# A change to a kernel

A Trainium2 kernel in raw Bass. Each change is traced through the code before it is run; then its result is given, and at the end why.

## The inputs

From the reference program:

~~~python
kernel_name = 'mk_seq_postln_d2_jaxref_r8_17a64d'
~~~

The reference program's inputs, by name, type and shape:

~~~text
L0_attn_x: float32 [8, 512, 128]
L0_attn_Wk: float32 [128, 128]
L0_attn_Wq: float32 [128, 128]
L0_attn_Wv: float32 [128, 128]
L0_attn_Wo: float32 [128, 128]
L0_attn_bo: float32 [128]
L0_attn_kln_g: float32 [8]
L0_attn_kln_b: float32 [8]
L0_attn_qln_g: float32 [8]
L0_attn_qln_b: float32 [8]
L0_ffn_gamma_x: float32 [128]
L0_ffn_gamma_slot: float32 [128]
L0_ffn_slot_embeds: float32 [8, 64, 128]
L0_ffn_w1: float32 [128, 512]
L0_ffn_w2: float32 [512, 128]
L1_attn_Wq: float32 [128, 128]
L1_attn_Wk: float32 [128, 128]
L1_attn_Wv: float32 [128, 128]
L1_attn_Wb: float32 [128, 16]
L1_attn_Wo: float32 [128, 128]
L1_attn_ln1: float32 [128]
L1_attn_ln2: float32 [128]
L1_attn_Wg: float32 [128, 512]
L1_attn_Wu: float32 [128, 512]
L1_attn_Wd: float32 [512, 128]
L1_ffn_w1_w: float32 [512, 128]
L1_ffn_w1_s: float32 [512]
L1_ffn_w2_w: float32 [512, 128]
L1_ffn_w2_s: float32 [512]
L1_ffn_h1_w: float32 [512, 512]
L1_ffn_h1_s: float32 [512]
L1_ffn_h2_w: float32 [512, 512]
L1_ffn_h2_s: float32 [512]
L1_ffn_w3_w: float32 [128, 512]
L1_ffn_w3_s: float32 [128]
~~~

## The kernel

This version passes the check below. Parts that the changes do not touch are left out, as marked.

~~~python
from contextlib import ExitStack
import numpy as np
import concourse.bass as bass
from concourse import mybir
F32 = mybir.dt.float32
F32R = mybir.dt.float32r
BF16 = mybir.dt.bfloat16
I32 = mybir.dt.int32
ALU = mybir.AluOpType
ACT = mybir.ActivationFunctionType
X = mybir.AxisListType.X
P = 128
B, S, D = 8, 512, 128
NT = S // P
NH, HD = 16, 8
NG = NH // 4
# ... lines 17 to 26 left out
QUARTER = NC // 4
# ... lines 28 to 38 left out
CREDIT = 1
# ... lines 40 to 43 left out
        self.engine = dict(uses)
# ... lines 45 to 50 left out
    def bank(self, use):
        return self.banks[self.order.index(use) % len(self.banks)]
    def filled(self, use, i):
        return i * len(self.order) + self.order.index(use) + 1
    def emptied(self, use, i):
        return i * self.total[self.engine[use]] + self.ordinal[use]
# ... lines 57 to 70 left out
    def bank(self, use):
        return self.place[use]
    def wait_free(self, pe, use, now, before):
        k = [u for _, u in self.seq].index(use)
        for part, index in ((self.seq[:k], now), (self.seq, before)):
# ... lines 76 to 81 left out
        self.eng, self.sem, self.base, self.n, self.first, self.per = eng, done, i * per, 0, first, per
# ... lines 83 to 92 left out
    def step(self, ins):
        self.mark(ins)
        self.complete()
    def end(self, name):
        assert self.n == self.per, (name, self.n, self.per)
def build(nc, A, out, taps=None):
    ctx = ExitStack()
    with ctx:
        def sb(name, shape, dt=F32):
            return ctx.enter_context(nc.sbuf_tensor(name, shape, dt))
        def sem(name):
            return ctx.enter_context(nc.semaphore(name))
        ps = ctx.enter_context(nc.psum_tensor("ps", [P, 8, 512], F32))
        q_rep = nc.dram_tensor("q_rep", (NH, 4, HD, S), F32, kind="Internal").ap()
        k_rep = nc.dram_tensor("k_rep", (NH, 4, HD, S), F32, kind="Internal").ap()
# ... lines 108 to 113 left out
        ident = sb("ident", [P, P])
        ident_b = sb("ident_b", [P, P], BF16)
        mask_qk = sb("mask_qk", [P, P], BF16)
        w_qkv = sb("w_qkv", [P, 3 * D])
        w_out = sb("w_out", [P, D])
        bias_o = sb("bias_o", [P, D])
        qk_gb = sb("qk_gb", [P, 4])
        slot_T = sb("slot_T", [P, N])
        gamma_x = sb("gamma_x", [P, 1])
        gamma_s = sb("gamma_s", [P, 1])
# ... lines 124 to 132 left out
        warm = sb("warm", [P, 1])
        ARENA = 36736
        arena = sb("arena", [P, ARENA])
        qr = sb("qr", [P, NG, S], F32R)
        kr = sb("kr", [P, NG, S], F32R)
        hilo = sb("hilo", [P, 2, 2, S], F32R)
# ... lines 139 to 173 left out
        class Heads:
            def __init__(self, c):
# ... lines 176 to 183 left out
                self.qk = c.take(NC, 10, HD)
# ... lines 185 to 196 left out
        qk = c1.take(NT, 2 * D)
# ... lines 198 to 226 left out
        qk_sq = c1.take(NT, 2 * D)
        qk_n = qk_sq
        heads_sq = qk_sq.rearrange("p t (w d) -> p (t w) d", d=HD)
        qk_T = c1.take(2, S)
# ... lines 231 to 241 left out
        raw_w = c0.take(4, P)
        raw_slot = c0.take(4, P)
# ... lines 244 to 271 left out
        live_u = [ps[:, 6 + k, 0:QUARTER * HD * CH].rearrange("p (c v j) -> p c v j", v=HD, j=CH) for k in range(2)]
        live_w = [ps[:, 6 + k, QUARTER * HD * CH:2 * QUARTER * HD * CH].rearrange("p (c j d) -> p c j d", j=CH, d=HD) for k in range(2)]
# ... lines 274 to 283 left out
        gate = c2.take(2, S)
        up = c2.take(2, S)
        w_s = [c2.take(QUARTER * HD, CH, HD + 1) for _ in range(2)]
        k_u = [c2.take(QUARTER * HD, HD, CH + 1) for _ in range(2)]
        live = [tile[:, :, :, CH].rearrange("p (c v) d -> p c v d", v=HD) for tile in k_u]
        v_neg = [tile[:, :, :, HD].rearrange("p (c v) j -> p c v j", v=HD) for tile in w_s]
# ... lines 290 to 296 stand in the diff
        consts = sem("consts")
        w_ready = sem("w_ready")
        w_taken = sem("w_taken")
        w_final = sem("w_final")
        rep_init = sem("rep_init")
        pool_done, act_done, dve_done = sem("pool_done"), sem("act_done"), sem("dve_done")
# ... lines 303 to 305 left out
        f_ready, f_act, f_dve = sem("f_ready"), sem("f_act"), sem("f_dve")
# ... lines 307 to 311 left out
        qk_squared, qk_normed = sem("qk_squared"), sem("qk_normed")
        split_done, split_stored = sem("split_done"), [sem("q_split_stored"), sem("k_split_stored")]
        rep_loaded = [sem("rep_loaded_low"), sem("rep_loaded_high")]
# ... lines 315 to 346 left out
        setup_pool = sem("setup_pool")
        counted = [g_ready, g_act, tail_done, scan_done, w_placed, v_negated, f_ready, f_act, f_dve, pv_ready, pv_act, v_placed, front_done, x_loaded, x_biased, t_ready, t_act, t_dve, n_ready, n_act, n_dve, moe_done, rec_done, qk_squared, qk_normed, split_done, *split_stored, *rep_loaded, *max_placed, k_ready, k_dve, s_ready, s_taken, p_ready, p_taken, p_causal, x1_ready, xr_ready, top_ready, inv_ready, x2_ready, proj_stored, x2_stored, m_ready, m_act, m_dve, pairs_made, l_squared, l_kb, norms_done, x2_added, h_done, a1_ready, a1_act, a1_dve, a2_ready, a2_act, a2_dve, gated1, gated2, qk_made, qkd_done, om_made, om_summed, ln3_done, ln4_done, hn_done, x3_ready, x4_ready, stored, dve_done, *sc_loaded, pre_loaded, pre_stored, wy_done, *x2_loaded, h_added, h_squared, o_stored, o_loaded, hist_kept, x1_done]
        F = Handoff(f_ready, {"act": f_act, "dve": f_dve}, [],
                    [("xT", "act")] + [(f"qkv{t}", "act") for t in range(NT)]
                    + [("qT", "dve"), ("kT", "dve"), ("nm0", "dve")])
        K = Handoff(k_ready, {"dve": k_dve}, [], [("nm1", "dve")])
        V = Handoff(pv_ready, {"act": pv_act}, [6], [(f"pvT{g}", "act") for g in range(NG)])
        N1 = Handoff(n_ready, {"act": n_act, "dve": n_dve}, [],
                     [(f"pv{g}", "dve") for g in range(NG)] + [("aT", "act"), ("ao", "dve"), ("x1T", "act")])
# ... lines 356 to 371 left out
        turns2 = ([(A2, f"{n}{c}", (2 * c + j) % 4) for c in range(HC) for j, n in enumerate("ab")]
                  + [(A2, "m0", 4), (A2, "m1", 5), (A2, "m2", 0), (A2, "m3", 1), (A1, "wo", 2), (A1, "hT", 3)]
                  + [(A1, f"{n}{c}", (2, 4, 0, 2)[c] + j)
                     for c in range(HC) for j, n in enumerate("gu")]
# ... lines 376 to 386 left out
        p_units = [(g, jt, pr) for g in range(NG) for jt in range(NT) for pr in range(2)]
        p_off = [0, 512, 896, 1152]
        PU = len(p_units) // NG
# ... lines 390 to 400 left out
        pairs = Ring(None, seq, {**{u: 2 * (k % 2) for k, u in enumerate(turns)}, **{u: 6 for u in beside}})
        assert len(turns) % 2 == 0
        shared = [(F, "xT", 7), (T, "L0", 5), (T, "L1", 7), (T, "L2", 4), (F, "qkv0", 5), (XE, beside[0], 7), (F, "qkv1", 4),
                  (F, "qkv2", 5), (XE, beside[1], 7), (F, "qkv3", 4), (T, "L3", 5), (XE, beside[2], 7), (T, "M0", 4),
                  (T, "M1", 5), (XE, beside[3], 7), (T, "M2", 4), (T, "M3", 5)]
        shared += [(hand, use, (7, 5, 4)[k % 3]) for k, (hand, use) in enumerate([
            (K, "nm1"), (T, "cT0"), (T, "cT1"), (F, "qT"), (F, "kT"), (T, "cT2"), (T, "cT3"), (N1, "pv0"), (T, "dT0"),
            (T, "dT1"), (T, "dT2"), (T, "dT3"), (T, "sn"), (N1, "pv1"), (T, "slots"), (N1, "pv2"), (T, "h0"), (N1, "pv3"),
            (T, "h1"), (N1, "aT"), (T, "h2"), (T, "h3"), (G, "x2T"), (N1, "ao"), (G, "c0"), (G, "c1"), (G, "c2"), (G, "c3"),
            (T, "pr"), (T, "mo"), (F, "nm0"), (N1, "x1T")])]
        ring = Ring(None, [(hand, use) for hand, use, _ in shared], {use: bank for _, use, bank in shared})
# ... lines 412 to 417 left out
        def bank_of(R, use, b):
# ... lines 419 to 424 left out
            return ring.bank(use) if use in ring.place else R.bank(use)
# ... lines 426 to 449 left out
        def score_rows(p):
            qc = p.qc.rearrange("p (c j) d -> p c j d", j=CH)
            kc = p.kc.rearrange("p (c j) d -> p c j d", j=CH)
            return [(p.qk[:, :, at:at + r + 1, :], kc[:, :, 0:r + 1, :],
# ... lines 454 to 456 left out
        def _(sp):
            def load(dst, src, loaded=w_loaded, **kw):
                sp.dma_start(dst, src, **kw).then_inc(loaded, 16)
            def load_x(b, first=False):
                if not first:
                    sp.wait_ge(x_biased, CREDIT + b)
                    sp.wait_ge(f_ready, CREDIT + F.filled("xT", b - 1))
# ... lines 464 to 472 stand in the diff
            load(gamma_x[:, :], col("L0_ffn_gamma_x"), w_first)
            load(gamma_s[:, :], col("L0_ffn_gamma_slot"), w_first)
            load(bias_o[:, :], A["L0_attn_bo"].partition_broadcast(P), w_first)
            sp.wait_ge(w_gb, 4 * 16)
            load(qk_gb[:, :], gb_d.rearrange("j h d -> (h d) j"), w_first, allow_slow_non_contiguous=True)
            load(f_s3[:, :], col("L1_ffn_w3_s"))
            for j, n in enumerate(("Wq", "Wk", "Wv")):
                load(w_mix[:, j * D:(j + 1) * D], A[f"L1_attn_{n}"])
            load(w_mix[:, 3 * D:], A["L1_attn_Wb"])
            load(ln12[:, 0:1], col("L1_attn_ln1"))
            load(ln12[:, 1:2], col("L1_attn_ln2"))
            load(e_w1, A["L0_ffn_w1"])
            load(e_w2, A["L0_ffn_w2"].rearrange("(c p) d -> p c d", p=P))
            load(w_o1[:, :], A["L1_attn_Wo"])
            for j, n in enumerate(("w1", "w2", "h1", "h2")):
                load(f_s[:, j, :], A[f"L1_ffn_{n}_s"].rearrange("(c p) -> p c", p=P), allow_slow_non_contiguous=True)
            sp.wait_ge(setup_pool, 4)
            sp.dma_start(q_rep[:, 3, :, :], ones_zeros[:, 0, :]).then_inc(rep_init, 16)
            sp.dma_start(k_rep[:, 3, :, :], ones_zeros[:, 1, :]).then_inc(rep_init, 16)
            sp.wait_ge(rep_init, 32)
            def replicate(b):
                def store_part(j, c, part):
                    sp.dma_start((q_rep, k_rep)[j][:, c, :, :], hilo[:, j, part, :].bitcast(F32)).then_inc(split_stored[j], 16)
                sp.wait_ge(f_dve, CREDIT + F.emptied("qT", b))
                store_part(0, 0, 0)
                store_part(0, 1, 0)
                sp.wait_ge(f_dve, CREDIT + F.emptied("kT", b))
                store_part(1, 0, 0)
                store_part(1, 2, 0)
                sp.wait_ge(split_done, CREDIT + 2 * b + 1)
                store_part(0, 2, 1)
                sp.wait_ge(split_done, CREDIT + 2 * b + 2)
                store_part(1, 1, 1)
            def load_half(b, half):
                if b > 0:
                    sp.wait_ge(p_ready, CREDIT + (b - 1) * len(p_units) + (half + 1) * (len(p_units) // 2))
                for j, dst in enumerate((qr, kr)):
                    sp.wait_ge(split_stored[j], CREDIT + (b + 1) * 48)
                    gs = slice(2 * half, 2 * half + 2)
                    sp.dma_start(dst[:, gs, :].bitcast(F32),
                                 (q_rep, k_rep)[j].rearrange("(g h) c d t -> (h c d) g t", g=NG)[:, gs, :]) \
                        .then_inc(rep_loaded[half], 16)
            def place_maxima(b, h):
                sp.wait_ge((f_dve, k_dve)[h], CREDIT + (F.emptied("nm0", b), K.emptied("nm1", b))[h])
                for g in range(2 * h, 2 * h + 2):
                    rows = slice(4 * NT * (g % 2), 4 * NT * (g % 2) + 4 * NT)
                    sp.dma_start(qr[24:P:32, g, :].bitcast(F32), nm_T[h][rows, :]).then_inc(max_placed[h], 16)
# ... lines 520 to 550 left out
            def turn(b, kept, tail, x):
                place_maxima(b, 1)
                replicate(b + 1)
                load_half(b + 1, 0)
                load_half(b + 1, 1)
                if kept is not None:
                    store_heads(kept)
                if tail is not None:
                    store(tail)
                    store_x2(tail)
                place_maxima(b + 1, 0)
                if x is not None:
# ... lines 563 to 571 stand in the diff
            turn(1, None, None, 3)
            turn(2, None, 0, 4)
            turn(3, None, 1, 5)
            for b in range(4, B - 2):
                turn(b, b - 4, b - 2, b + 2)
            turn(B - 2, B - 6, B - 4, None)
# ... lines 578 to 583 left out
            load(raw_f1, A["L1_ffn_w1_w"].rearrange("(c p) d -> p c d", p=P), raw_loaded)
            load(raw_f2, A["L1_ffn_w2_w"].rearrange("(c p) d -> p c d", p=P), raw_loaded)
            load(raw_w3, A["L1_ffn_w3_w"], raw_loaded)
            load(raw_h1, A["L1_ffn_h1_w"].rearrange("(c p) d -> p c d", p=P), raw_loaded)
# ... lines 588 to 595 left out
            def load_tile(t, h):
                sp.wait_ge(om_made, CREDIT + (t - 1) * 8)
                for half in range(2):
                    rows = slice(half * P // 2, (half + 1) * P // 2)
                    sp.dma_start(sc[h][rows, :], scan_d[t, half * B // 2:(half + 1) * B // 2, :, :].rearrange("b h w -> (b h) w")) \
# ... lines 601 to 618 left out
            def step(t, mlp, done, h):
                if mlp is not None:
                    turn_o(mlp, mlp == 0)
                if 2 <= t + 1 < N2:
                    load_tile(t + 1, 1 - h)
                if done is not None:
                    store_x4(done)
                if mlp is not None and t + 1 < N2:
                    sp.wait_ge(a1_dve, CREDIT + A1.emptied("fo", mlp))
                    load_x2(t + 1, 1 - h)
# ... lines 629 to 638 left out
            keep(B - 2, slice(0, SCW), sc_loaded)
            sp.wait_ge(l_kb, CREDIT + (B - 1) * 5 + 4)
            sp.wait_ge(wy_done, CREDIT + B * DVE_WY)
            keep(B - 1, slice(0, scanned), sc_loaded)
            heads_ready(B - 1)
            keep(B - 1, slice(scanned, SCW), [scores_kept] * 2)
            store_heads(B - 1)
            store_heads(B - 2)
            load(raw_h2, A["L1_ffn_h2_w"].rearrange("(c p) d -> p c d", p=P), last_raw_loaded)
# ... lines 648 to 650 left out
            load(w_g, A["L1_attn_Wg"], late_loaded)
            load(w_u, A["L1_attn_Wu"], late_loaded)
            load(w_d, A["L1_attn_Wd"].rearrange("(c p) d -> p c d", p=P), late_loaded)
# ... lines 654 to 665 left out
        def _(g):
            g.memset(ident[:, :], 0.0).then_inc(setup_pool, 1)
            g.memset(mask_qk[:, :], 0.0).then_inc(setup_pool, 1)
            g.memset(ones_zeros[:, 0, :], 0.0).then_inc(setup_pool, 1)
            g.memset(ones_zeros[:, 1, :], 1.0).then_inc(setup_pool, 1)
            g.wait_ge(setup_pool, 4)
            g.affine_select(out=ident[:, :], in_=ident[:, :], compare_op=ALU.not_equal, fill=1.0,
                            base=0, pattern=[[-1, P]], channel_multiplier=1).then_inc(setup_pool, 1)
            g.affine_select(out=mask_qk[:, :], in_=mask_qk[:, :], compare_op=ALU.is_ge, fill=MASK,
                            base=0, pattern=[[-1, P]], channel_multiplier=1).then_inc(setup_pool, 1)
            g.wait_ge(setup_pool, 6)
            g.tensor_copy(ident_b[:, :], ident[:, :]).then_inc(setup_pool, 1)
            for x in counted:
                g.sem_inc(x, CREDIT)
            g.memset(v_aug, 1.0).then_inc(setup_pool, 1)
            def squares(b):
                g.wait_ge(f_act, CREDIT + F.emptied(f"qkv{NT - 1}", b))
                g.wait_ge(qk_normed, CREDIT + b)
                g.tensor_tensor(qk_sq, qk, qk, ALU.mult).then_inc(qk_squared, 1)
            def low_part(b, j):
                g.wait_ge(f_dve, CREDIT + F.emptied(("qT", "kT")[j], b))
                g.tensor_tensor(hilo[:, j, 1, :], qk_T[:, j, :], hilo[:, j, 0, :].bitcast(F32), ALU.subtract) \
                    .then_inc(split_done, 1)
            def place_v(b):
                g.wait_ge(pv_ready, CREDIT + b * len(V.order))
                g.tensor_tensor(v_aug[:, :, :, 0:HD], v_new.rearrange("p t (h d) -> p t h d", d=HD),
                                v_aug[:, :, :, HD:HD + 1].broadcast_to([P, NT, NH, HD]), ALU.mult).then_inc(v_placed, 1)
# ... lines 693 to 704 left out
            def squares_heads(b, front):
# ... lines 706 to 710 left out
                if front is not None:
                    g.wait_ge(f_ready, CREDIT + F.filled("kT", front))
# ... lines 713 to 740 left out
            def slot(i, moe, front, pre):
                for gg in range(NG):
                    for jt in range(NT):
                        if i is not None:
                            causal(i, gg, jt)
                        if front is not None:
                            if (gg, jt) == (0, 1):
                                squares(front)
                            if (gg, jt) == Q_TURNED:
                                low_part(front, 0)
                            if (gg, jt) == K_TURNED:
                                low_part(front, 1)
                        if pre is not None and (gg, jt) == (2, 1):
                            squares_heads(pre, front)
                if front is not None:
                    place_v(front)
# ... lines 757 to 764 left out
                    score_products(pre)
            def last_slot():
                for gg in range(NG):
                    for jt in range(NT):
                        causal(B - 1, gg, jt)
                        if (gg, jt) == (0, 1):
# ... lines 771 to 781 stand in the diff
            slot(2, 1, 3, None)
            with g.Fori(0, B - 4) as i:
                slot(i + 3, i + 2, i + 4, i)
            last_slot()
            def out_products(t, h, q, x3_first):
                cs = slice(q * QUARTER, (q + 1) * QUARTER)
                half, hs = q // 2, slice(q % 2 * QUARTER, (q % 2 + 1) * QUARTER)
# ... lines 789 to 793 left out
                for r, at in PAIRS:
                    g.tensor_tensor(o_m[half][r][:, hs, :, 0:HD], state[h][:, cs, :, :],
                                    qc[:, cs, r, :].unsqueeze(2).broadcast_to([P, QUARTER, HD, HD]), ALU.mult)
                    last = g.tensor_tensor(o_m[half][r][:, hs, :, HD:HD + r + 1], u_c[h][:, cs, :, 0:r + 1],
# ... lines 798 to 814 left out
            def step(scan, mlp, last, h, ahead=None, gated=0):
                if last is not None:
                    for c in range(gated, HC):
                        gate_ab(last, c)
                if ahead is not None:
                    out_products(scan, h, 0, False)
                if mlp is not None:
                    normalise_h(mlp, 1 - h)
                    for c in range(HC):
                        gate_gu(mlp, c)
                if scan is not None:
                    if ahead is None:
                        out_products(scan, h, 0, False)
                    out_products(scan, h, 1, False)
                    out_products(scan, h, 2, ahead is not None)
                    if ahead is not None:
                        gate_ab(ahead, 0)
                        gate_ab(ahead, 1)
                    out_products(scan, h, 3, True)
# ... lines 834 to 844 left out
        def _(pe):
            def turn_weights(bank, srcs):
                for k, src in enumerate(srcs):
                    last = pe.transpose(ps[:, bank, k * P:(k + 1) * P], src, ident[:, :])
                return last
            def turn_mlp_weights():
                pe.wait_ge(raw_loaded, 4 * 16)
                for j, job in enumerate(s_jobs):
# ... lines 853 to 858 left out
                    turn_weights(j % 4, job).then_inc(w_ready, 1)
                pe.wait_ge(w_taken, len(s_jobs))
            def fill(use, turn):
                ring.wait_free(pe, use, *turn)
                return ps[:, ring.bank(use), :]
            def transposes(use, turn, srcs):
                bank = fill(use, turn)
                for k, src in enumerate(srcs):
                    last = pe.transpose(bank[0:src.shape[1], k * P:(k + 1) * P], src, ident[:, :])
# ... lines 868 to 871 left out
            def project_qkv(b, turn, t):
                pe.wait_ge(f_act, CREDIT + F.emptied("xT", b))
                pe.matmul(fill(f"qkv{t}", turn)[:, 0:3 * D], xT[:, t * P:(t + 1) * P], w_qkv[:, :],
                          start=True, stop=True).then_inc(f_ready, 1)
            def transpose_qk(b, turn, j):
                if j == 0:
                    pe.wait_ge(qk_normed, CREDIT + b + 1)
                transposes(("qT", "kT")[j], turn, [qk_n[:, t, j * D:(j + 1) * D] for t in range(NT)]).then_inc(f_ready, 1)
            def scores_for_maxima(b, use, turn):
                k = int(use[1:])
                if k in (0, NX // 2):
                    pe.wait_ge(rep_loaded[k * 2 // NX], CREDIT + (b + 1) * 32)
                it, pr, gs = x_units[k]
                pairs.wait_free(pe, use, *turn)
                at = pairs.bank(use)
                if use in beside:
                    ring.wait_free(pe, use, *turn)
# ... lines 889 to 891 left out
                banks = [ps[:, at + n, 0:len(gs) * w].rearrange("p (n w) -> p n w", w=w) for n in range(2)]
                for j, gg in enumerate(gs):
# ... lines 894 to 902 left out
            def idle_matmuls(n, bank=6):
                for _ in range(n):
                    pe.matmul(ps[:, bank, :], ident_b[:, :], mask_qk[:, :].unsqueeze(1).broadcast_to([P, 4, P]),
                              start=True, stop=True)
# ... lines 907 to 920 left out
            def products(b, gg, jt):
# ... lines 922 to 925 left out
                pe.wait_ge(p_causal, CREDIT + b * NG * NT + gg * NT + jt + 1)
# ... lines 927 to 936 left out
            def transpose_att(b, turn):
                pe.wait_ge(n_dve, CREDIT + N1.emptied(f"pv{NG - 1}", b))
# ... lines 939 to 1004 left out
            def slot(b, moe, front, tail, before, last=False):
# ... lines 1006 to 1027 left out
                for gg in range(NG + 1):
                    for jt in range(NT):
# ... lines 1030 to 1035 left out
                        if b is not None and (gg, jt) == (NG, 2):
                            ring.wait_free(pe, "h0", *turn)
                            idle_matmuls(2, ring.bank("h0"))
# ... lines 1039 to 1096 left out
                if chain_only:
                    idle_matmuls(4, 0)
                if b is not None:
                    turn_products(b, turn, 3)
                if chain_only:
                    idle_matmuls(4, 0)
# ... lines 1103 to 1109 left out
                if tail is not None:
                    if moe is None:
                        idle_matmuls(40)
                    transpose_x2(tail, turn)
                if chain_only:
                    idle_matmuls(4, 0)
                if b is not None:
                    project_att(b, turn)
                if chain_only:
                    idle_matmuls(2, 0)
# ... lines 1120 to 1122 left out
                def maxima_to(end):
                    nonlocal x_at
                    while x_at < end:
                        if front is not None:
                            if chain_only:
                                idle_matmuls(2)
# ... lines 1129 to 1134 left out
                for end, piece in zip(UNITS_TO, pieces):
# ... lines 1136 to 1138 left out
                    if end == X_AT and b is not None:
                        if front is not None and not filled:
                            idle_matmuls(2)
# ... lines 1142 to 1144 left out
                    elif filled and front is not None:
                        idle_matmuls(2)
                maxima_to(X_LATE)
                if front is not None and not filled:
                    idle_matmuls(4)
# ... lines 1150 to 1174 stand in the diff
            now = slot(2, 1, 3, 0, now)
            with pe.Fori(0, B - 4) as i:
                slot(i + 3, i + 2, i + 4, i + 1, {N1: i + 2, K: i + 2, XE: i + 2, AS: i + 2, T: i + 1, F: i + 3, XL: i + 3, G: i})
            turn = slot(B - 1, B - 2, None, B - 3,
                        {N1: B - 2, K: B - 2, XE: B - 2, AS: B - 2, T: B - 3, F: B - 1, XL: B - 1, G: B - 4}, True)
            def taken(R, use, i=0):
                pe.wait_ge(R.taken[R.engine[use]], CREDIT + R.emptied(use, i))
            def late_bank(use):
                return ps[:, border[TL, use], :]
            def turn_late(use, srcs):
                for k, src in enumerate(srcs):
                    r = pe.transpose(late_bank(use)[:, k * P:(k + 1) * P], src, ident[:, :])
# ... lines 1187 to 1199 left out
            def late_turn_x2(b):
                pe.wait_ge(x2_ready, CREDIT + b + 1)
                for t in range(NT):
                    r = pe.transpose(ps[:, border_proj[b]["x2T"], t * P:(t + 1) * P], y_sq[:, t, :], ident[:, :])
                r.then_inc(g_ready, 1)
            def late_project(b, j):
                w = NH if j == 3 else D
                pe.matmul(ps[0:w, border_proj[b][f"c{j}"], :], w_mix[:, j * D:j * D + w], x2T, start=True, stop=True) \
# ... lines 1208 to 1213 left out
            taken(V, f"pvT{NG - 1}", B - 1)
            for t in range(NT):
                r = pe.transpose(ps[:, border_x1T, t * P:(t + 1) * P], xr[:, t, :], ident[:, :])
# ... lines 1217 to 1283 left out
            idle_matmuls(30, border_proj[B - 1]["x2T"])
# ... lines 1285 to 1357 left out
            def step(mlp, last, h, before, o_at=0, h_at=2):
                now = {hand: t for hand, t in ((A1, mlp), (A2, last)) if t is not None}
                turn = (now, before)
                if last is not None:
                    gates_ab(last, turn)
                elif mlp is not None:
                    pe.wait_ge(om_summed, CREDIT + 5)
                    idle_matmuls(32, 5)
                for k in range(HC):
                    if last is not None:
                        layer_m(last, turn, k)
                    if mlp is not None and k == o_at:
                        project_o(mlp, turn)
                        if last is None:
                            idle_matmuls(24, 5)
                    if mlp is not None and k == h_at:
                        turn_h(mlp, turn)
                if mlp is not None:
                    gates_gu(mlp, turn)
                if last is not None:
                    layer_n(last, turn, 0)
                    layer_n(last, turn, 1)
                if mlp is not None:
                    mlp_out(mlp, turn)
                if last is not None:
                    layer_n(last, turn, 2)
                    layer_n(last, turn, 3)
                    last_out(last, turn, (lambda: turn_x3(mlp, turn, 1 - h)) if mlp is not None else None)
                elif mlp is not None:
                    idle_matmuls(26, 5)
                    turn_x3(mlp, turn, 1 - h)
                return now
# ... lines 1390 to 1401 left out
        def _(act):
# ... lines 1403 to 1413 left out
            def take_xT(b):
                act.wait_ge(qk_normed, CREDIT + b)
                take(F, "xT", b, xT, lambda p: p).then_inc(f_act, 1)
            def take_qkv(b, t):
                if t == 0:
                    act.wait_ge(qk_normed, CREDIT + b)
                    act.wait_ge(v_placed, CREDIT + b)
                take(F, f"qkv{t}", b, qk[:, t, :], lambda p: p[:, 0:2 * D])
                act.activation(v_new[:, t, :], ps[:, ring.bank(f"qkv{t}"), 2 * D:3 * D], ACT.Copy).then_inc(f_act, 1)
            def exponential(b, gg, jt, pr):
# ... lines 1424 to 1432 left out
                act.activation(prob[:, gg % 2, 2 * pr:2 * pr + 2, p_off[jt]:p_off[jt] + w],
                               ps[:, bank:bank + 2, 0:w], ACT.Exp).then_inc(p_taken, 1)
# ... lines 1435 to 1440 left out
            def take_logits(b, n, t):
                j, dst = {"L": (0, comb), "M": (1, disp_T)}[n]
                R, _ = moe_of(b)
                act.wait_ge(top_ready, CREDIT + b * 8 + 4 * (j if R is T else 1 - j) + t + 1)
                take(R, f"{n}{t}", b, dst[:, t, :], lambda p: p, ACT.Exp, bias=neg_top[:, j, t:t + 1],
                     accum_out=z_sum[:, j, t:t + 1]).then_inc(R.taken["act"], 1)
            def take_combine(b, t):
                R, _ = moe_of(b)
                take(R, f"cT{t}", b, comb_T[:, :, t * P:(t + 1) * P],
                     lambda p: p.rearrange("p (c s) -> p c s", c=4)).then_inc(R.taken["act"], 1)
            def take_gathered(b):
                R, _ = moe_of(b)
# ... lines 1453 to 1457 left out
            def take_slots(b):
                R, _ = moe_of(b)
                take(R, "slots", b, slots, lambda p: p, ACT.Identity, scale=gamma_x[:, 0:1]).then_inc(R.taken["act"], 1)
            def take_hidden(b, c):
                R, _ = moe_of(b)
                take(R, f"h{c}", b, (h_T if R is T else h_T_late)[:, c, :], lambda p: p, ACT.Gelu).then_inc(R.taken["act"], 1)
            def take_expert_out(b):
                R, _ = moe_of(b)
# ... lines 1466 to 1484 left out
            def slot(b, moe, front, tail, last=False):
# ... lines 1486 to 1490 left out
                for gg in range(NG):
# ... lines 1492 to 1539 left out
                if last:
                    return
                if moe is not None:
                    take_expert_out(moe)
                if b is not None:
                    act.activation(warm[:, :], ident[:, 0:1], ACT.Exp)
# ... lines 1546 to 1554 stand in the diff
            slot(2, 1, 3, 0)
            with act.Fori(0, B - 4) as i:
                slot(i + 3, i + 2, i + 4, i + 1)
            slot(B - 1, B - 2, None, B - 3, True)
            def normed(dst, y, s):
                for t in range(NT):
# ... lines 1561 to 1571 left out
            act.activation(warm[:, :], ident[:, 0:1], ACT.Exp)
# ... lines 1573 to 1603 left out
            def take2(H, use, t, dst, src=lambda p: p, func=ACT.Copy, **kw):
                act.wait_ge(H.ready, CREDIT + H.filled(use, t))
                return act.activation(dst, src(ps[:, ring2.bank(use), :]), func, **kw)
# ... lines 1607 to 1640 left out
            def place_wv(t, h, q):
                act.wait_ge(sc_loaded[h], CREDIT + (t - h) * 16 + 48)
                cs = slice(q * QUARTER, (q + 1) * QUARTER)
# ... lines 1644 to 1647 left out
            def keep_history(t, h, q):
                act.wait_ge(scan_done, CREDIT + t * DVE_SCAN + 4 * QUARTER * (q + 1))
                cs = slice(q * QUARTER, (q + 1) * QUARTER)
# ... lines 1651 to 1657 left out
            def step(scanned, mlp, last, done, h, more=True, behind=None):
                if last is not None:
                    for c in range(HC):
                        take_ab(last, c)
                        if c == 1 and behind is not None:
                            keep_history(behind, 1 - h, 3)
                            place_behind(behind, 1 - h, 3)
                if scanned is not None:
                    keep_history(scanned, h, 0)
                    place_behind(scanned, h, 0)
                if mlp is not None:
                    square_h(mlp)
                if done is not None:
                    apply_x4(done)
                if mlp is not None:
                    take2(A1, "hT", mlp, hn_T).then_inc(a1_act, 1)
                if last is not None:
                    for c in range(HC):
                        take_m(last, c)
                if scanned is not None and last is None:
                    keep_history(scanned, h, 1)
                    place_behind(scanned, h, 1)
                if mlp is not None:
                    take_gu(mlp, last, 0)
                if scanned is not None and last is not None:
                    keep_history(scanned, h, 1)
                    place_behind(scanned, h, 1)
                if mlp is not None:
                    for c in range(1, HC):
                        take_gu(mlp, last, c)
                if scanned is not None:
                    keep_history(scanned, h, 2)
                    place_behind(scanned, h, 2, more)
                if last is not None:
                    take_n(last, 0)
                    take_n(last, 1)
                if scanned is not None and last is not None:
                    keep_history(scanned, h, 3)
                if last is not None:
                    take_n(last, 2)
                    take_n(last, 3)
                if mlp is not None:
                    apply_x3(mlp, 1 - h)
                    take2(A1, "x3T", mlp, x3_T).then_inc(a1_act, 1)
                if scanned is not None and last is not None:
                    place_behind(scanned, h, 3, more)
# ... lines 1704 to 1733 left out
        def _(v):
# ... lines 1735 to 1746 left out
            def moments(o, y, stats, s, n):
# ... lines 1748 to 1752 left out
                o.mark(v.tensor_tensor(s[:, 1, 0:n], mean_e, mean_o, ALU.subtract))
# ... lines 1754 to 1762 left out
            def apply(o, dst, y, s, root):
                for t in range(NT):
                    r = v.tensor_scalar(dst[:, t, :], y[:, t, :], s[:, 0, t:t + 1], root[:, t:t + 1], ALU.subtract, ALU.mult)
# ... lines 1766 to 1769 left out
                return v.tensor_tensor(dst, y, s.unsqueeze(2).broadcast_to([P, n, D]), ALU.mult)
            def centre_weights(o):
                v.wait_ge(att_turned, 1)
                o.step(v.tensor_reduce(centre, ps[:, 6, 0:2 * D].rearrange("p (g d) -> p g d", d=HD), X, ALU.add))
                o.step(v.tensor_scalar(centre, centre, -1.0 / HD, None, ALU.mult))
# ... lines 1775 to 1798 stand in the diff
            def arrived(R, use, b):
                v.wait_ge(R.ready, CREDIT + R.filled(use, 0 if R is TL else b))
                return ps[:, bank_of(R, use, b), :]
            def norms(b, between=None):
                o = Order(v, front_done, DVE_FRONT, b, CREDIT)
                o.between = between
                v.wait_ge(qk_squared, CREDIT + b + 1)
                o.step(v.tensor_reduce(qk_var, qk_sq.rearrange("p t (g d) -> p (t g) d", d=HD), X, ALU.add))
                o.step(v.tensor_scalar(qk_var, qk_var, RSQRT_SCALE / HD, RSQRT_SCALE * LN_EPS, ALU.mult, ALU.add))
                rsqrt(o, qk_r, qk_var, qk_t)
                v.tensor_tensor(qk_n.rearrange("p t (g d) -> p (t g) d", d=HD),
                                qk.rearrange("p t (g d) -> p (t g) d", d=HD),
                                qk_r.unsqueeze(2).broadcast_to([P, P, HD]), ALU.mult).then_inc(qk_normed, 1)
                o.end('DVE_FRONT')
            def take_qk_T(b, j):
                if j == 0:
                    v.wait_ge(split_done, CREDIT + 2 * b)
                    for stored_all in split_stored:
                        v.wait_ge(stored_all, CREDIT + b * 48)
                for dst in (qk_T[:, j, :], hilo[:, j, 0, :]):
                    r = v.tensor_scalar(dst, arrived(F, ("qT", "kT")[j], b), qk_gb[:, 2 * j:2 * j + 1],
                                        qk_gb[:, 2 * j + 1:2 * j + 2], ALU.mult, ALU.add)
                r.then_inc(f_dve, 1)
            def maximum(b, use):
                k = int(use[1:])
                it, pr, gs = x_units[k]
# ... lines 1825 to 1828 left out
                v.tensor_reduce(heads[:, 2 * pr:2 * pr + 2, gs[0]:gs[-1] + 1],
                                ps[:, at:at + 2, 0:len(gs) * w].rearrange("p q (n w) -> p q n w", w=w),
                                X, ALU.max, negate=True).then_inc(s_taken, 1)
            def take_maxima(b, h):
                v.wait_ge(max_placed[h], CREDIT + b * 32)
                v.tensor_copy(nm_T[h].bitcast(F32R), arrived((F, K)[h], f"nm{h}", b)[0:2 * NH, 0:P]) \
                    .then_inc((f_dve, k_dve)[h], 1)
# ... lines 1836 to 1858 left out
            def top(b, n, t):
                R, _ = moe_of(b)
                v.tensor_reduce(neg_top[:, "LM".index(n), t:t + 1], arrived(R, f"{n}{t}", b), X, ALU.max, negate=True) \
                    .then_inc(top_ready, 1)
            def take_dispatch(b, c):
                R, _ = moe_of(b)
                v.tensor_copy(disp[:, :, c * P:(c + 1) * P],
                              arrived(R, f"dT{c}", b).rearrange("p (t n) -> p t n", t=NT)).then_inc(R.taken["dve"], 1)
            def attend(b, g):
                pv = arrived(N1, f"pv{g}", b).rearrange("p (t h d) -> p t h d", t=NT, h=4)
                v.reciprocal(rec, pv[:, :, :, HD]).then_inc(rec_done, 1)
                v.wait_ge(rec_done, CREDIT + b * NG + g + 1)
# ... lines 1871 to 1966 left out
            def sum_scores(b):
                p = heads_of(b)
                v.wait_ge(qk_made, CREDIT + b + 1)
                v.tensor_reduce(p.qkd, p.qk, X, ALU.add).then_inc(qkd_done, 1)
# ... lines 1971 to 2105 left out
            def border_tokens(fold):
# ... lines 2107 to 2152 left out
                scale_heads(last)
                advance(*fold_of(last), DVE_WY + 1)
                scale_queries(last)
                for _ in score_products(last):
                    pass
# ... lines 2158 to 2167 stand in the diff
            slot(0, None, 1, None, None, None)
            slot(1, 0, 2, None, None, None)
            slot(2, 1, 3, 0, None, None)
            slot(3, 2, 4, 1, 0, None)
            with v.Fori(0, B - 5) as i:
# ... lines 2173 to 2177 left out
            v.wait_ge(setup_dve, DVE_SETUP + 1)
            def arrived2(H, use, t):
                v.wait_ge(H.ready, CREDIT + H.filled(use, t))
                return ps[:, ring2.bank(use), :]
            def scan(t, h, o):
                v.wait_ge(sc_loaded[h], CREDIT + (t - h) * 16 + 48)
                kt = s_kd[h].rearrange("p d (c j) -> p c d j", j=CH)
                for c in range(NC):
                    half, at = c // QUARTER % 2, c % QUARTER
                    after = live[(c + 1) // QUARTER % 2]
                    rows = slice(at * HD, (at + 1) * HD)
                    now_u = live_u[half][:, at, :, :]
                    if at == 0:
                        v.wait_ge(w_placed, CREDIT + t * 4 + c // QUARTER + 1)
                    yield o.mark(v.tensor_tensor(w_s[half][:, rows, :, 0:HD],
                                                 live[half][:, at, :, :].unsqueeze(2).broadcast_to([P, HD, CH, HD]),
                                                 live_w[half][:, at, :, :].unsqueeze(1).broadcast_to([P, HD, CH, HD]), ALU.mult))
                    if at == 0:
                        v.wait_ge(v_negated, CREDIT + t * 4 + c // QUARTER + 1)
                    yield o.mark(v.tensor_reduce(now_u, w_s[half][:, rows, :, :], X, ALU.add, negate=True))
                    yield o.mark(v.tensor_tensor(k_u[half][:, rows, :, 0:CH], now_u.unsqueeze(2).broadcast_to([P, HD, HD, CH]),
# ... lines 2199 to 2201 left out
                    yield o.mark(v.tensor_reduce(after[:, (c + 1) % QUARTER, :, :], k_u[half][:, rows, :, :], X, ALU.add))
                o.end('DVE_SCAN')
            def sum_out(t, half, r):
                if half == 0:
                    v.wait_ge(o_stored, CREDIT + t * 16)
                v.wait_ge(om_made, CREDIT + t * 8 + 4 * half + r + 1)
                oc = o_c.rearrange("p v (c j) -> p c j v", j=CH)
                v.tensor_reduce(oc[:, half * HALF:(half + 1) * HALF, r, :], o_m[half][r][:, :, :, 0:HD + r + 1], X, ALU.add) \
# ... lines 2210 to 2239 left out
            def step(scanned, mlp, done, h, early_x3=False):
                further = upto = lambda n: None
                if scanned is not None:
                    o_scan = Order(v, scan_done, DVE_SCAN, scanned, CREDIT)
                    steps = scan(scanned, h, o_scan)
                    further = lambda n: advance(o_scan, steps, n)
                    upto = lambda n: advance(o_scan, steps, max(n - o_scan.n, 0))
                upto(AT_Y)
                if mlp is not None:
                    for r in range(CH):
                        sum_out(mlp, 1, r)
                        further(1 if early_x3 else 2)
                if done is not None:
                    o_x4 = Order(v, ln4_done, DVE_LN4, done, CREDIT)
                    add_x4(done, 1 - h)
                upto(AT_H_FIRST if early_x3 else AT_H)
                if mlp is not None:
                    residual_h(mlp, 1 - h, further if done is None else lambda n: moments_x4(done, o_x4))
                    if done is not None:
                        roots(mlp, lambda k: st_both[:, :, k, :])
                    else:
                        roots(mlp, lambda k: st_h[:, k, :])
                elif done is not None:
                    moments_x4(done, o_x4)
                    roots(done + 2, lambda k: st4[:, k, :])
                if done is not None:
                    centred(o_x4, st4)
                    o_x4.end('DVE_LN4')
                if early_x3:
                    upto(AT_X)
                    norm_x3(mlp, 1 - h, Order(v, ln3_done, DVE_LN, mlp, CREDIT))
                if scanned is not None:
                    upto(AT_S if mlp is not None else AT_FIRST)
                    for r in range(CH):
                        sum_out(scanned, 0, r)
                        further(2)
                further(DVE_SCAN)
                if mlp is not None and not early_x3:
                    norm_x3(mlp, 1 - h, Order(v, ln3_done, DVE_LN, mlp, CREDIT))
# ... lines 2279 to 2282 left out
                step(i, i - 1, i - 3, i % 2)
            step(None, 7, 5, 0)
            step(None, None, 6, 1)
            step(None, None, 7, 0)
Q_TURNED, K_TURNED = (1, 3), (2, 0)
# ... lines 2288 to 2294 stand in the diff
DVE_WY = 9
DVE_SCAN = 4 * NC
DVE_NORMS = 12
DVE_LN = 20
DVE_LN4 = 12
DVE_H = 8
# ... lines 2301 to 2315 left out
~~~

## The check

Each version is built for the chip and then run in the instruction-level simulator with its race detector on. The run must end, and the outputs must be finite and agree with the reference within bounds. A version can fail by a data race, a semaphore race, a deadlock, NaN or inf, wrong values, a read of memory that it has not written, or a refusal by the build. The simulator fills memory that was never written with NaN and refuses most reads of bytes that still belong to an earlier tile.

## Change 1, to the kernel above

~~~diff
--- before.py
+++ after.py
@@ -290,7 +290,8 @@
         st_both = slot_T[:, 256:256 + 64].rearrange("p (k a b) -> p k a b", k=2, a=8)
         st_h, st4 = st_both[:, 0], st_both[:, 1]
         st3 = slot_T[:, 320:352].rearrange("p (a b) -> p a b", a=8)
-        w_att, w_gb, w_first = sem("w_att"), sem("w_gb"), sem("w_first")
+        w_att, w_gb, w_first, w_proj = sem("w_att"), sem("w_gb"), sem("w_first"), sem("w_proj")
+        proj_turned, proj_taken, gb_scaled = sem("proj_turned"), sem("proj_taken"), sem("gb_scaled")
         att_turned, slot_turned, att_taken, slot_taken = (
             sem("att_turned"), sem("slot_turned"), sem("att_taken"), sem("slot_taken"))
         w_loaded = sem("w_loaded")
@@ -464,9 +465,10 @@
                 sp.dma_start(xb, A["L0_attn_x"][bass.ds(b, 1), :, :].rearrange("o (t p) d -> p (o t) d", p=P)) \
                     .then_inc(x_loaded, 16)
             col = lambda n: A[n].rearrange("(d o) -> d o", o=1)
-            for j, n in enumerate(("Wq", "Wk", "Wv", "Wo")):
+            for j, n in enumerate(("Wq", "Wk", "Wv")):
                 load(raw_w[:, j, :], A[f"L0_attn_{n}"], w_att)
             load_x(0, True)
+            load(raw_w[:, 3, :], A["L0_attn_Wo"], w_proj)
             for j, n in enumerate(("qln_g", "qln_b", "kln_g", "kln_b")):
                 load(gb_d[j, :, :], A[f"L0_attn_{n}"].partition_broadcast(NH), w_gb)
             load(raw_slot, A["L0_ffn_slot_embeds"].rearrange("e t d -> (e t) d").rearrange("(c p) d -> p c d", p=P), w_first)
@@ -563,9 +565,16 @@
                     load_x(x)
                 if tail is not None:
                     load_heads(tail)
-            replicate(0)
-            load_half(0, 0)
-            load_half(0, 1)
+            sp.wait_ge(f_dve, CREDIT + F.emptied("qT", 0))
+            for c, part in ((0, 0), (1, 0)):
+                sp.dma_start(q_rep[:, c, :, :], hilo[:, 0, part, :].bitcast(F32)).then_inc(split_stored[0], 16)
+            sp.wait_ge(split_done, CREDIT + 1)
+            sp.dma_start(q_rep[:, 2, :, :], hilo[:, 0, 1, :].bitcast(F32)).then_inc(split_stored[0], 16)
+            sp.wait_ge(split_stored[0], CREDIT + 48)
+            for half in range(2):
+                gs = slice(2 * half, 2 * half + 2)
+                sp.dma_start(qr[:, gs, :].bitcast(F32), q_rep.rearrange("(g h) c d t -> (h c d) g t", g=NG)[:, gs, :]) \
+                    .then_inc(rep_loaded[half], 16)
             load_x(1)
             place_maxima(0, 0)
             turn(0, None, None, 2)
@@ -771,11 +780,14 @@
                             squares_heads(B - 4, None)
                 squares_heads(B - 3, None)
             g.wait_ge(setup_pool, 8)
+            g.wait_ge(qk_normed, CREDIT)
+            for t in range(NT):
+                g.wait_ge(f_act, CREDIT + F.emptied(f"qkv{t}", 0))
+                last = g.tensor_tensor(qk_sq[:, t, :], qk[:, t, :], qk[:, t, :], ALU.mult)
+            last.then_inc(qk_squared, 1)
+            low_part(0, 0)
+            place_v(0)
             g.wait_ge(w_first, W_FIRST * 16)
-            squares(0)
-            low_part(0, 0)
-            low_part(0, 1)
-            place_v(0)
             add_bias(0, True)
             slot(0, None, 1, None)
             slot(1, 0, 2, None)
@@ -1150,25 +1162,29 @@
                 return now
             first = ({F: 0, XL: 0}, {})
             pe.wait_ge(setup_pool, 7)
-            pe.wait_ge(w_att, 4 * 16)
-            turn_weights(6, [raw_w[:, j, :] for j in range(4)]).then_inc(att_turned, 1)
+            pe.wait_ge(w_att, 3 * 16)
+            turn_weights(6, [raw_w[:, j, :] for j in range(3)]).then_inc(att_turned, 1)
             transpose_x(0, first)
             pe.wait_ge(att_taken, 1)
             for t in range(NT):
                 project_qkv(0, first, t)
-            pe.wait_ge(w_final, 1)
-            turn_weights(6, [raw_slot[:, j, :] for j in range(4)]).then_inc(slot_turned, 1)
+            pe.wait_ge(w_proj, 16)
+            turn_weights(3, [raw_w[:, 3, :]]).then_inc(proj_turned, 1)
             transpose_qk(0, first, 0)
             transpose_qk(0, first, 1)
-            pe.wait_ge(slot_taken, 1)
-            idle_matmuls(38)
+            pe.wait_ge(proj_taken, 1)
+            idle_matmuls(30, 3)
             pe.wait_ge(split_stored[1], CREDIT + 48)
-            idle_matmuls(12)
+            idle_matmuls(12, 3)
             for k in range(X_LATE):
-                idle_matmuls(2)
+                idle_matmuls(2, 4)
                 scores_for_maxima(0, f"x{k}", first)
+                if k == 3:
+                    pe.wait_ge(w_final, 1)
+                    turn_weights(6, [raw_slot[:, j, :] for j in range(4)]).then_inc(slot_turned, 1)
                 if k == NM_AT:
                     transpose_maxima(0, first, 0)
+            pe.wait_ge(slot_taken, 1)
             now = slot(0, None, 1, None, first[0])
             pe.wait_ge(w_final, 2)
             now = slot(1, 0, 2, None, now)
@@ -1546,9 +1562,22 @@
                     take_x1(b)
                 if moe is not None:
                     take_combined(moe)
+            act.wait_ge(setup_pool, 7)
+            act.activation(warm[:, :], ident[:, 0:1], ACT.Exp)
             take_xT(0)
             for t in range(NT):
                 take_qkv(0, t)
+            act.wait_ge(rep_init, 32)
+            act.wait_ge(f_dve, CREDIT + F.emptied("kT", 0))
+            for c, part in ((0, 0), (2, 0)):
+                act.dma_start(k_rep[:, c, :, :], hilo[:, 1, part, :].bitcast(F32)).then_inc(split_stored[1], 16)
+            act.wait_ge(split_done, CREDIT + 2)
+            act.dma_start(k_rep[:, 1, :, :], hilo[:, 1, 1, :].bitcast(F32)).then_inc(split_stored[1], 16)
+            act.wait_ge(split_stored[1], CREDIT + 48)
+            for half in range(2):
+                gs = slice(2 * half, 2 * half + 2)
+                act.dma_start(kr[:, gs, :].bitcast(F32), k_rep.rearrange("(g h) c d t -> (h c d) g t", g=NG)[:, gs, :]) \
+                    .then_inc(rep_loaded[half], 16)
             act.wait_ge(setup_pool, 8)
             slot(0, None, 1, None)
             slot(1, 0, 2, None)
@@ -1775,24 +1804,21 @@
                 o.step(v.tensor_tensor(w_qkv[:, 0:2 * D].rearrange("p (g d) -> p g d", d=HD),
                                        ps[:, 6, 0:2 * D].rearrange("p (g d) -> p g d", d=HD),
                                        centre.unsqueeze(2).broadcast_to([P, 2 * NH, HD]), ALU.add))
-                o.step(v.tensor_copy(w_qkv[:, 2 * D:3 * D], ps[:, 6, 2 * D:3 * D]))
-                v.tensor_copy(w_out[:, :], ps[:, 6, 3 * D:4 * D]).then_inc(att_taken, 1)
+                v.tensor_copy(w_qkv[:, 2 * D:3 * D], ps[:, 6, 2 * D:3 * D]).then_inc(att_taken, 1)
+                v.wait_ge(w_first, W_FIRST * 16)
+                v.tensor_scalar(qk_gb[:, :], qk_gb[:, :], float(D) ** -0.25, None, ALU.mult).then_inc(gb_scaled, 1)
             def norm_slots(o):
-                v.wait_ge(w_first, W_FIRST * 16)
                 o.step(v.tensor_tensor(slot_sq, raw_slot, raw_slot, ALU.mult))
                 o.step(v.tensor_reduce(slot_n, slot_sq, X, ALU.add))
                 o.step(v.tensor_scalar(slot_n, slot_n, 1e-24, RSQRT_SCALE, ALU.max, ALU.mult))
                 rsqrt(o, slot_r, slot_n, slot_t)
                 o.step(v.tensor_scalar(slot_r, slot_r, float(D) ** 0.5, None, ALU.mult))
                 o.step(scaled(raw_slot, raw_slot, slot_r, 4))
-                o.step(v.tensor_tensor(gamma_s[:, :], gamma_s[:, :], gamma_x[:, :], ALU.mult))
-                v.tensor_scalar(qk_gb[:, :], qk_gb[:, :], float(D) ** -0.25, None, ALU.mult).then_inc(w_final, 1)
+                v.tensor_tensor(gamma_s[:, :], gamma_s[:, :], gamma_x[:, :], ALU.mult).then_inc(w_final, 1)
             def finish_weights(o):
                 v.wait_ge(slot_turned, 1)
+                v.wait_ge(w_final, 1)
                 v.tensor_scalar(slot_T[:, :], ps[:, 6, :], gamma_s[:, 0:1], None, ALU.mult).then_inc(slot_taken, 1)
-                v.wait_ge(w_final, 1)
-                take_qk_T(0, 0)
-                take_qk_T(0, 1)
                 v.wait_ge(w_loaded, W_REST * 16)
                 v.tensor_scalar(w_mix[:, :], w_mix[:, :], ln12[:, 0:1], None, ALU.mult).then_inc(w_final, 1)
                 o.end('DVE_SETUP')
@@ -2158,10 +2184,19 @@
                 sum_scores(last)
             o = Order(v, setup_dve, DVE_SETUP, 0, 0)
             centre_weights(o)
+            norms(0)
+            v.wait_ge(gb_scaled, 1)
+            take_qk_T(0, 0)
+            take_qk_T(0, 1)
+            v.wait_ge(split_done, CREDIT + 1)
+            v.wait_ge(f_dve, CREDIT + F.emptied("kT", 0))
+            v.tensor_tensor(hilo[:, 1, 1, :], qk_T[:, 1, :], hilo[:, 1, 0, :].bitcast(F32), ALU.subtract).then_inc(split_done, 1)
+            v.wait_ge(proj_turned, 1)
+            v.tensor_copy(w_out[:, :], ps[:, 3, 0:D]).then_inc(proj_taken, 1)
             norm_slots(o)
-            norms(0)
-            finish_weights(o)
             for k in range(X_LATE):
+                if k == 4:
+                    finish_weights(o)
                 maximum(0, f"x{k}")
                 if k == NM_AT:
                     take_maxima(0, 0)
@@ -2288,7 +2323,7 @@
 AT_Y, AT_H_FIRST, AT_H, AT_X, AT_S, AT_FIRST = 4, 21, 26, 58, 60, 44
 W_FIRST = 5
 W_REST = 1 + 4 + 2 + 2 + 1 + 4
-DVE_SETUP = 18
+DVE_SETUP = 16
 DVE_FRONT = 10
 DVE_TAIL = 27
 DVE1 = 24
~~~

### Trace

1. The diff, hunk by hunk.
- Semaphores: adds `w_proj`, `proj_turned`, `proj_taken`, `gb_scaled`.
- SP loads: Wq, Wk, Wv on `w_att`; Wo alone into `raw_w[:, 3, :]` on `w_proj`.
- SP start: `replicate(0)` and both `load_half(0, ·)` become q-only stores and loads.
- Pool: squares per `t`; `low_part(0, 0)` and `place_v(0)` move before the `w_first` wait; `low_part(0, 1)` goes.
- PE: three weights turn in bank 6, Wo in bank 3, slots in bank 6 at `k == 3`; idle matmuls move to banks 3 and 4.
- ACT: early `warm`; k-side DMAs.
- DVE setup: `w_out` copy, `qk_gb` scaling and `take_qk_T` move; the k low part now runs here; `finish_weights` moves to `k == 4`.
- `DVE_SETUP` 18 becomes 16.

2. Does the step count agree? `norms` has two steps plus `rsqrt`, and `DVE_FRONT` is 10, so `rsqrt` makes 8. Old setup: 4 in `centre_weights`, 3 before `rsqrt`, 8, then 3 (scale, scaled, gamma), which is 18. New: 3 + 3 + 8 + 2 = 16, so `o.end('DVE_SETUP')` holds.

3. Are unstepped writes read too early? The `w_qkv` V copy carries `att_taken`, which PE awaits before `project_qkv`. The `gamma_s` product carries `w_final`; `finish_weights` now has `v.wait_ge(w_final, 1)` ahead of its read. The `qk_gb` product carries `gb_scaled`, awaited before `take_qk_T(0, 0)`. The Trainium skill's Vector page warns that the pipeline drain does not protect a same-engine read of a fresh `[P,1]` scalar; each of these has a semaphore wait.

4. `w_first` loads are raw_slot, gamma_x, gamma_s, bias_o and qk_gb: five, equal to `W_FIRST`. DVE waits for all 80 before scaling `qk_gb`, so `norm_slots` needs no second wait. `w_att` gets 48 and PE waits 48; `w_proj` gets 16 and PE waits 16.

5. Pool squares. `f_act` uses are xT, qkv0 to qkv3, so tile t is awaited at CREDIT + 2 + t: 3, 4, 5, 6. `take_qkv` puts the increment on its second activation, after the `qk[:, t, :]` one on a FIFO engine. The last product carries `qk_squared`; each core runs its own instructions in order on its own partitions, and completion joins all eight. `low_part(0, 0)` waits `f_dve` at CREDIT + 1. `place_v(0)` reads `v_new` after the wait on qkv3, and `v_aug` after `setup_pool` 8. One question remains: is `xT` in the same bytes as `qk_sq`, so that squaring tile 0 hits PE still reading xT? The declaration of `xT` is left out; `qk_sq` is its own `c1.take`. No printed line shows an overlap.

6. Split order. Pool raises `split_done` to CREDIT + 1. DVE waits for that and for `f_dve` CREDIT + 2 (its own kT write), then makes `hilo[:, 1, 1, :]` and raises `split_done` to CREDIT + 2. So SP's wait at CREDIT + 1 can only be met first by q, and ACT's at CREDIT + 2 needs k. The operands are the ones `low_part(0, 1)` used; both SBUF inputs start at partition 0, which avoids the quadrant hazard.

7. ACT DMAs. It stores c = 0 and 2 from the high part and c = 1 from the low, matching `store_part(1, …)`. `k_rep[:, 3]` comes from SP and ACT waits `rep_init` 32. After its own 48 it loads both halves of `kr`. Each `rep_loaded[half]` gets 16 from SP's qr and 16 from ACT's kr; PE waits CREDIT + 32, so both must be complete. Could SP's batch-1 increments fill in? `load_half(1, half)` waits `p_ready` CREDIT + 16 or + 32, which needs batch-0 score work after PE has met these waits. No.

8. Could batch 1 overwrite DRAM or hilo early? `replicate(1)` follows `place_maxima(0, 1)`, which waits for nm1 of batch 0; that depends on maxima from both halves, hence on completed k_rep and q_rep loads. `take_qk_T(1, 0)` waits both `split_stored` at CREDIT + 48, so hilo is no longer being read. `place_maxima(0, 0)` writes qr row 24 of each head after nm0, which follows the loaded half 0.

9. Banks. Wo is turned into bank 3, copied by DVE, and PE waits `proj_taken` before `idle_matmuls(30, 3)`. x0 is the first score pair in 2 and 3 and follows on PE. qT uses bank 7 and kT bank 5. Idle work in bank 4: its last reader is ACT for qkv3, complete before `qk_squared`, hence before the `qk_normed` that PE awaited. nm0 is index 30 of the ring list, 30 % 3 = 0, bank 7, so nothing reads bank 4 in this loop.

10. Bank 6 at `k == 3`: old content was released by `att_taken`. Default-bank-6 idle matmuls do not run before `slot_taken`. The `beside` units also use banks 6 and 7; are any below `X_LATE`? Their ring entries need XE, and `first` holds only F and XL, so they belong to later slots.

11. Deadlock check. DVE: att_turned; norms (ACT, Pool); take qT, kT; low k (needs Pool q low); proj; norm_slots; x0 to x3; finish. PE: Wo turn, transposes, waits proj_taken, split_stored[1], x0, x1, x2 after x0 taken, x3 after x1 taken, then w_final 1, slot turn, x4. DVE reaches `slot_turned` after taking x3, which PE issued before the turn. `w_final` 1 was raised before x0. No cycle. `X_LATE` must exceed 4: widths 128 to 512 over two pairs give about 12 units per half, 24 in all, and nm0 needs the first 12 before it, inside the loop. The trip exists.

12. SP is not held: all `w_first` and `w_loaded` loads precede its `f_dve` wait, so DVE's wait on `W_REST * 16` is met. ACT waits `setup_pool` 7 only for `ident`, complete at 5; `warm` is rewritten only behind ACT's wait on `f_dve` for kT, which follows ACT's `f_act` increments.

13. Lifetimes of c0. `raw_slot` now lives through qk_T, hilo and norms of batch 0, and its scratch is written after them. Their offsets against c1 are left out. Previously ACT could write `qk` alongside them; `qk_T` used to be written after `slot_taken` and is now written before the slot reads. No printed line shows an alias. Batch-1 writers stay behind PE's `slot(0, …)`, after `slot_taken`.

14. Weighing: counts, banks and hand-overs all close. The riskiest access is the longer life of raw_slot with early `qk_T` writes, an unprinted placement; among printed lines, the riskiest is the shared `rep_loaded` fill from two queues, closed by PE's wait at `CREDIT + (b + 1) * 32`. The forecast is a pass, with the arena as the residual doubt.

Verdict before the run: it passes the check (chance of passing: 79 in 100).

### Result

The version passed the check. It also gave the right result on a Trainium2 chip.

## Why change 1 passed

A near version failed with a data race:

~~~text
PsumBankConflict: PSUM bank conflict (core 0): DVE READ(ps) and the earlier PE WRITE(ps) both use PSUM bank 7, partitions 0-31, and nothing orders them: the earlier instruction is PE instruction #173 and engine DVE is only synchronized with PE instructions through #163.
Prior Instruction I-1767 :  PE Matmult out=[dt.float32@ps_set+3584:[[4096, 128], [1, 512]]] in=[dt.bfloat16@mask_qk_set:[[128, 128], [0, 4], [1, 128]], dt.bfloat16@ident_b_set:[[128, 128], [1, 128]]] start_tensor_calc=True stop_tensor_calc=True tile_size=(128, 128) tile_position=(0, 0) 
[cut]
~~~

From that version to this one:

~~~diff
--- before.py
+++ after.py
@@ -1178,5 +1178,5 @@
             idle_matmuls(12, 3)
             for k in range(X_LATE):
-                idle_matmuls(2, ring.bank("qT"))
+                idle_matmuls(2, 4)
                 scores_for_maxima(0, f"x{k}", first)
                 if k == 3:
~~~

The easiest place to break was the warm-up inside the `X_LATE` loop: PE issues extra matmuls whose bank no wait protects, while DVE is still reading other results. `idle_matmuls(2, 4)` keeps it right. In batch 0, bank 4 holds `qkv1` and `qkv3`. ACT reads them and raises `f_act`; Pool's squares wait on that, and `qk_normed` follows, which PE awaits in `transpose_qk`. Score pairs outside `beside` use banks 0 to 3.

The near version wrote `ring.bank("qT")`. In the cycle `(7, 5, 4)[k % 3]`, `qT` is entry 3 and `nm0` entry 30, so both use bank 7. After `transpose_maxima`, later trips wrote bank 7 with no wait on `f_dve`, while `take_maxima(0, 0)` read `[0:2*NH, 0:P]`, which is partitions 0-31. The message names a DVE read of bank 7, partitions 0-31, and an `ident_b` by `mask_qk` PE matmul #173, with DVE synchronized only through #163. The DVE read is likely `nm0`'s; the message does not print its line.

The rule comes from the message, and the Trainium skill's PSUM page agrees: two engines on one bank and quadrant need ordering. The near version on a chip: not run.

The trace in hindsight. The forecast was right. Step 9 decided it: it placed `nm0` in bank 7 and closed bank 4 through `qkv3`, `qk_squared` and `qk_normed`. It did not spell out that bank 7 would have been the trap. One sentence is too broad: step 13 keeps every batch-1 writer behind PE's `slot(0, …)`, but SP issues `load_x(1)` right after the qr loads, and its printed waits, on `x_biased` and on `f_ready` for batch 0's `xT`, do not name `slot_taken`. Recounted: setup steps 3 + 3 + 8 + 2 = 16, `f_act` waits 3 to 6, `W_REST` 14, `p_units` 32. Steps 5 and 13 rested on left-out placements of `xT` and the `c0` arena, step 10 on the left-out `beside` units, and step 11 on a guess of "about 12 units per half". The simulator pass settles these for the checker, and the correct chip result was seen for the same version.

To carry over. When filler matmuls are put into a loop, map their PSUM bank against every use of that bank during the loop, including a later ring entry such as `nm0` that shares the bank of an already consumed `qT`.
